# Numeric square terms moved into a packed scratch area of the weight staging buffer, with the Vector engine's per-tile order rearranged

A Trainium2 kernel in raw Bass, reviewed for correctness before it was run.

## The reference

~~~python
import numpy as np
import jax
import jax.numpy as jnp
def _softmax(x, axis=-1):
    return jax.nn.softmax(x, axis=axis)
def _gelu(x):
    return jax.nn.gelu(x, approximate=True)
def _silu(x):
    return jax.nn.silu(x)
def _sigmoid(x):
    return jax.nn.sigmoid(x)
def _layernorm(x, axis=-1, eps=1e-05):
    m = jnp.mean(x, axis=axis, keepdims=True)
    v = jnp.var(x, axis=axis, keepdims=True)
    return (x - m) / jnp.sqrt(v + eps)
def _scatter_add(tgt, idx, src, axis=0):
    return tgt.at[idx].add(src)
def _segment_sum(src, seg, n):
    return jax.ops.segment_sum(src, seg, n)
kernel_name = 'mk_rec_standalone_d1_rec_r8_3dcadc'
def setup_inputs(seed: int=0):
    np.random.seed(seed)
    _w = jnp.asarray
    def _rec_inputs():
        import jax
        import jax.numpy as jnp
        _rk = jax.random.key(seed)
        r_x_num = -0.00338568 + 1.0005 * jax.random.normal(jax.random.fold_in(_rk, 1), (1024, 13), jnp.float32)
        r_x_cat = jnp.stack([jax.random.randint(jax.random.fold_in(jax.random.fold_in(_rk, 2), 0), (1024,), 2, 12500, jnp.int32), jax.random.randint(jax.random.fold_in(jax.random.fold_in(_rk, 2), 1), (1024,), 1, 99999, jnp.int32), jax.random.randint(jax.random.fold_in(jax.random.fold_in(_rk, 2), 2), (1024,), 0, 12500, jnp.int32), jax.random.randint(jax.random.fold_in(jax.random.fold_in(_rk, 2), 3), (1024,), 5, 12500, jnp.int32), jax.random.randint(jax.random.fold_in(jax.random.fold_in(_rk, 2), 4), (1024,), 20, 99993, jnp.int32), jax.random.randint(jax.random.fold_in(jax.random.fold_in(_rk, 2), 5), (1024,), 0, 99993, jnp.int32), jax.random.randint(jax.random.fold_in(jax.random.fold_in(_rk, 2), 6), (1024,), 2, 99999, jnp.int32), jax.random.randint(jax.random.fold_in(jax.random.fold_in(_rk, 2), 7), (1024,), 2, 99995, jnp.int32), jax.random.randint(jax.random.fold_in(jax.random.fold_in(_rk, 2), 8), (1024,), 0, 99999, jnp.int32), jax.random.randint(jax.random.fold_in(jax.random.fold_in(_rk, 2), 9), (1024,), 2, 99986, jnp.int32), jax.random.randint(jax.random.fold_in(jax.random.fold_in(_rk, 2), 10), (1024,), 4, 99999, jnp.int32), jax.random.randint(jax.random.fold_in(jax.random.fold_in(_rk, 2), 11), (1024,), 15, 99999, jnp.int32), jax.random.randint(jax.random.fold_in(jax.random.fold_in(_rk, 2), 12), (1024,), 0, 99989, jnp.int32), jax.random.randint(jax.random.fold_in(jax.random.fold_in(_rk, 2), 13), (1024,), 5, 99990, jnp.int32), jax.random.randint(jax.random.fold_in(jax.random.fold_in(_rk, 2), 14), (1024,), 2, 99996, jnp.int32), jax.random.randint(jax.random.fold_in(jax.random.fold_in(_rk, 2), 15), (1024,), 3, 99994, jnp.int32), jax.random.randint(jax.random.fold_in(jax.random.fold_in(_rk, 2), 16), (1024,), 0, 99998, jnp.int32), jax.random.randint(jax.random.fold_in(jax.random.fold_in(_rk, 2), 17), (1024,), 13, 99998, jnp.int32), jax.random.randint(jax.random.fold_in(jax.random.fold_in(_rk, 2), 18), (1024,), 10, 12498, jnp.int32), jax.random.randint(jax.random.fold_in(jax.random.fold_in(_rk, 2), 19), (1024,), 0, 99999, jnp.int32), jax.random.randint(jax.random.fold_in(jax.random.fold_in(_rk, 2), 20), (1024,), 0, 99995, jnp.int32), jax.random.randint(jax.random.fold_in(jax.random.fold_in(_rk, 2), 21), (1024,), 1, 99998, jnp.int32), jax.random.randint(jax.random.fold_in(jax.random.fold_in(_rk, 2), 22), (1024,), 1, 99997, jnp.int32), jax.random.randint(jax.random.fold_in(jax.random.fold_in(_rk, 2), 23), (1024,), 2, 99989, jnp.int32), jax.random.randint(jax.random.fold_in(jax.random.fold_in(_rk, 2), 24), (1024,), 6, 12500, jnp.int32), jax.random.randint(jax.random.fold_in(jax.random.fold_in(_rk, 2), 25), (1024,), 2, 99995, jnp.int32)], axis=1)
        return (r_x_num, r_x_cat)
    r_x_num, r_x_cat = _rec_inputs()
    def _L0_rec_setup():
        import jax, jax.numpy as jnp
        import numpy as np
        B = 2048
        N_NUM = 13
        N_FIELDS = 26
        VOCAB = 12500
        K = 64
        HIDDEN = [1024, 512, 256]
        DEEP_IN = N_NUM + N_FIELDS * K
        key = jax.random.key(seed)
        ks = jax.random.split(key, 16)
        x_num = jax.random.normal(ks[0], (B, N_NUM), dtype=jnp.float32)
        x_cat = jax.random.randint(ks[1], (B, N_FIELDS), 0, VOCAB, dtype=jnp.int32)
        bias = jnp.zeros((1,), dtype=jnp.float32)
        w_num = jax.random.normal(ks[2], (N_NUM, 1), dtype=jnp.float32) * 0.1
        lin_cat = jax.random.normal(ks[3], (N_FIELDS, VOCAB, 1), dtype=jnp.float32) * 0.01
        v_num = jax.random.normal(ks[4], (N_NUM, K), dtype=jnp.float32) * 0.01
        v_cat = jax.random.normal(ks[5], (N_FIELDS, VOCAB, K), dtype=jnp.float32) * 0.01
        W1 = jax.random.normal(ks[6], (DEEP_IN, HIDDEN[0]), dtype=jnp.float32) * (1.0 / np.sqrt(DEEP_IN))
        b1 = jnp.zeros((HIDDEN[0],), dtype=jnp.float32)
        W2 = jax.random.normal(ks[7], (HIDDEN[0], HIDDEN[1]), dtype=jnp.float32) * (1.0 / np.sqrt(HIDDEN[0]))
        b2 = jnp.zeros((HIDDEN[1],), dtype=jnp.float32)
        W3 = jax.random.normal(ks[8], (HIDDEN[1], HIDDEN[2]), dtype=jnp.float32) * (1.0 / np.sqrt(HIDDEN[1]))
        b3 = jnp.zeros((HIDDEN[2],), dtype=jnp.float32)
        Wo = jax.random.normal(ks[9], (HIDDEN[2], 1), dtype=jnp.float32) * (1.0 / np.sqrt(HIDDEN[2]))
        bo = jnp.zeros((1,), dtype=jnp.float32)
        return {'x_num': x_num, 'x_cat': x_cat, 'bias': bias, 'w_num': w_num, 'lin_cat': lin_cat, 'v_num': v_num, 'v_cat': v_cat, 'W1': W1, 'b1': b1, 'W2': W2, 'b2': b2, 'W3': W3, 'b3': b3, 'Wo': Wo, 'bo': bo}
    _L0_rec_all = _L0_rec_setup()
    _L0_rec_in = {k: v for k, v in _L0_rec_all.items() if k in ('bias', 'w_num', 'lin_cat', 'v_num', 'v_cat', 'W1', 'b1', 'W2', 'b2', 'W3', 'b3', 'Wo', 'bo')}
    del _L0_rec_all
    return {'r_x_num': r_x_num, 'r_x_cat': r_x_cat, 'L0_rec_bias': _L0_rec_in['bias'], 'L0_rec_w_num': _L0_rec_in['w_num'], 'L0_rec_lin_cat': _L0_rec_in['lin_cat'], 'L0_rec_v_num': _L0_rec_in['v_num'], 'L0_rec_v_cat': _L0_rec_in['v_cat'], 'L0_rec_W1': _L0_rec_in['W1'], 'L0_rec_b1': _L0_rec_in['b1'], 'L0_rec_W2': _L0_rec_in['W2'], 'L0_rec_b2': _L0_rec_in['b2'], 'L0_rec_W3': _L0_rec_in['W3'], 'L0_rec_b3': _L0_rec_in['b3'], 'L0_rec_Wo': _L0_rec_in['Wo'], 'L0_rec_bo': _L0_rec_in['bo']}
def reference(r_x_num, r_x_cat, L0_rec_bias, L0_rec_w_num, L0_rec_lin_cat, L0_rec_v_num, L0_rec_v_cat, L0_rec_W1, L0_rec_b1, L0_rec_W2, L0_rec_b2, L0_rec_W3, L0_rec_b3, L0_rec_Wo, L0_rec_bo):
    import jax
    import jax.numpy as jnp
    def _L0_rec_ref(x_num, x_cat, bias, w_num, lin_cat, v_num, v_cat, W1, b1, W2, b2, W3, b3, Wo, bo):
        import jax, jax.numpy as jnp
        import numpy as np
        B = 2048
        N_NUM = 13
        N_FIELDS = 26
        VOCAB = 12500
        K = 64
        HIDDEN = [1024, 512, 256]
        DEEP_IN = N_NUM + N_FIELDS * K
        fid = jnp.arange(N_FIELDS)[None, :]
        lin = bias + x_num @ w_num + lin_cat[fid, x_cat].sum(axis=1)
        vn = x_num[:, :, None] * v_num[None, :, :]
        vc = v_cat[fid, x_cat]
        v = jnp.concatenate([vn, vc], axis=1)
        sum_v = v.sum(axis=1)
        interactions = 0.5 * (sum_v * sum_v - (v * v).sum(axis=1)).sum(axis=1, keepdims=True)
        deep_in = jnp.concatenate([x_num, vc.reshape(vc.shape[0], -1)], axis=1)
        h = jax.nn.relu(deep_in @ W1 + b1)
        h = jax.nn.relu(h @ W2 + b2)
        h = jax.nn.relu(h @ W3 + b3)
        deep_out = h @ Wo + bo
        return lin + interactions + deep_out
    y = _L0_rec_ref(r_x_num, r_x_cat, L0_rec_bias, L0_rec_w_num, L0_rec_lin_cat, L0_rec_v_num, L0_rec_v_cat, L0_rec_W1, L0_rec_b1, L0_rec_W2, L0_rec_b2, L0_rec_W3, L0_rec_b3, L0_rec_Wo, L0_rec_bo)
    return y
_drawn_inputs = setup_inputs
def setup_inputs(seed=0):
    import zlib
    import numpy as np
    out = dict(_drawn_inputs(seed))
    spreads = {'L0_rec_b1': (0.0, 0.1), 'L0_rec_b2': (0.0, 0.1), 'L0_rec_b3': (0.0, 0.1)}
    factors = {}
    for name, (base, spread) in spreads.items():
        noise = np.random.default_rng([zlib.crc32(name.encode()), seed]).standard_normal(out[name].shape)
        drawn = base * np.exp(spread * noise) if base else spread * noise
        out[name] = jnp.asarray(drawn.astype(out[name].dtype))
    for name, factor in factors.items():
        out[name] = (out[name] * factor).astype(out[name].dtype)
    return out
~~~

## The kernel before

This version passed the check below.

~~~python
from contextlib import ExitStack
import concourse.bass as bass
from concourse import mybir
F32 = mybir.dt.float32
F32R = mybir.dt.float32r
I32 = mybir.dt.int32
ALU = mybir.AluOpType
ACT = mybir.ActivationFunctionType
AX_X = mybir.AxisListType.X
P = 128
BATCH = 1024
TILES = BATCH // P
FIELDS = 26
VOCAB = 12500
K = 64
ROW = K + 1
PAIR = 2 * ROW
N_NUM = 13
H1, H2, H3 = 1024, 512, 256
BANK = 512
HALVES = H1 // BANK
KB = FIELDS // 2
GROUPS = (KB + 1) // 2
BLOCKS = [list(range(2 * g, min(2 * g + 2, KB))) for g in range(GROUPS)]
EARLY = 8
PART = 32
NUM_K = 3 * PART
C_FM = H1
FM_COLS = ROW + 1
NUM_COLS = C_FM + FM_COLS
Z_FM = H3
RAW_SLOTS = 4
W2_CHUNK = H1 // H2
W2_CHUNKS = (H1 // P) // W2_CHUNK
CHUNKS = KB + W2_CHUNKS + 1
IN_FLIGHT = 2
NUM_LOAD_AFTER = 8
SPLIT_BEFORE = [3, 5, 8, 10, 12, 14, 15, 16, 17, 18]
LATE_TURNS = (3, 4)
GATHERED = 16
def deepfm(nc, table, x_cat, x_num_rows, x_num, v_num, w_num, W1, W2, W3, vectors, out):
    with ExitStack() as ctx:
        def sb(name, shape, dt=F32):
            return ctx.enter_context(nc.sbuf_tensor(name, shape, dt))
        def sem(name):
            return ctx.enter_context(nc.semaphore(name))
        raw = sb("raw", [P, RAW_SLOTS * H1])
        w1_hi = sb("w1_hi", [P, KB, H1], F32R)
        w1_lo = sb("w1_lo", [P, KB, H1], F32R)
        w2_hi = sb("w2_hi", [P, H1 // P, H2], F32R)
        w2_lo = sb("w2_lo", [P, H1 // P, H2], F32R)
        w3_hi = sb("w3_hi", [P, H2 // P, H3], F32R)
        w3_lo = sb("w3_lo", [P, H2 // P, H3], F32R)
        wnum = sb("wnum", [NUM_K, NUM_COLS], F32R)
        vectors_all = sb("vectors_all", [P, H2 + 2 * H3])
        b2, b3, wo = (vectors_all[:, a:b] for a, b in ((0, H2), (H2, H2 + H3), (H2 + H3, H2 + 2 * H3)))
        num_sq = sb("num_sq", [P, TILES])
        ident = sb("ident", [P, P])
        cat = sb("cat", [P, TILES * FIELDS], I32)
        wrap = sb("wrap", [P, TILES * FIELDS], I32)
        first_row = sb("first_row", [P, TILES * FIELDS], I32)
        rows = [sb(f"rows{p}", [P, FIELDS], I32) for p in range(2)]
        emb = [sb(f"emb{p}", [P, FIELDS * ROW]) for p in range(2)]
        xnum = [sb(f"xnum{p}", [NUM_K, P]) for p in range(2)]
        xnum_r = [sb(f"xnum_r{p}", [NUM_K, P], F32R) for p in range(2)]
        x_hi = [sb(f"x_hi{s}", [P, 2 * P], F32R) for s in range(2)]
        x_lo = [sb(f"x_lo{s}", [P, 2 * P], F32R) for s in range(2)]
        h = sb("h", [P, H1 + H2])
        h1, h2 = h[:, 0:H1], h[:, H1:]
        hT_hi = [sb(f"hT_hi{s}", [P, BANK], F32R) for s in range(2)]
        hT_lo = [sb(f"hT_lo{s}", [P, BANK], F32R) for s in range(2)]
        pair_sum = sb("pair_sum", [P, PAIR])
        pair_rest = sb("pair_rest", [P, PAIR])
        emb_sum = sb("emb_sum", [P, ROW])
        emb_sq = sb("emb_sq", [P, 1])
        total = sb("total", [P, ROW])
        score = sb("score", [P, 4])
        y = sb("y", [P, TILES])
        vnum_all, vnum_sq = h[:, 0:N_NUM * K], h[:, N_NUM * K:N_NUM * ROW]
        xnum_rows = h[:, H1:H1 + TILES * N_NUM]
        wnum_raw = emb[1][0:NUM_K, 0:NUM_COLS]
        sq_out = raw[:, 0:KB * P]
        deep_in = raw[:, 2 * H1:2 * H1 + H3]
        deep_out = raw[:, 2 * H1 + H3:2 * H1 + 2 * H3]
        ssq_out = raw[:, 3 * H1:3 * H1 + K]
        acc = [[ctx.enter_context(nc.psum_tensor(f"acc{p}{h}", [P, BANK], F32)) for h in range(HALVES)]
               for p in range(2)]
        xT = [ctx.enter_context(nc.psum_tensor(f"xT{s}", [P, BANK], F32)) for s in range(2)]
        hT = ctx.enter_context(nc.psum_tensor("hT", [P, BANK], F32))
        Z = ctx.enter_context(nc.psum_tensor("Z", [P, BANK], F32))
        cat_loaded = sem("cat_loaded")
        wnum_loaded = sem("wnum_loaded")
        vectors_loaded = sem("vectors_loaded")
        chunk_loaded = [sem(f"chunk_loaded{s}") for s in range(RAW_SLOTS)]
        xnum_loaded = [sem(f"xnum_loaded{p}") for p in range(2)]
        gathered = [[sem(f"gathered{p}{g}") for g in range(GROUPS)] for p in range(2)]
        gather_open = sem("gather_open")
        stored = sem("stored")
        first_row_ready = sem("first_row_ready")
        ident_zero = sem("ident_zero")
        ident_ready = sem("ident_ready")
        rows_step = sem("rows_step")
        rows_ready = sem("rows_ready")
        wnum_round = sem("wnum_round")
        wnum_ready = sem("wnum_ready")
        num_loaded = sem("num_loaded")
        num_step = sem("num_step")
        num_sq_ready = sem("num_sq_ready")
        w_hi_ready = sem("w_hi_ready")
        w_lo_ready = sem("w_lo_ready")
        xnum_round = sem("xnum_round")
        xnum_ready = sem("xnum_ready")
        x_turned = sem("x_turned")
        x_hi_ready = sem("x_hi_ready")
        x_lo_ready = sem("x_lo_ready")
        x_used = sem("x_used")
        acc_done = [sem(f"acc_done{h}") for h in range(HALVES)]
        h1_taken = [sem(f"h1_taken{h}") for h in range(HALVES)]
        h_turned = sem("h_turned")
        h_hi_ready = sem("h_hi_ready")
        h_lo_ready = sem("h_lo_ready")
        l2_done = sem("l2_done")
        h2_taken = sem("h2_taken")
        l3_done = sem("l3_done")
        fm_done = sem("fm_done")
        z_free = sem("z_free")
        pairs_summed = sem("pairs_summed")
        sum_done = sem("sum_done")
        sq_done = sem("sq_done")
        squares_ready = sem("squares_ready")
        deep_done = sem("deep_done")
        total_ready = sem("total_ready")
        ssq_ready = sem("ssq_ready")
        inter_ready = sem("inter_ready")
        y_ready = sem("y_ready")
        def slot(p, g):
            return (p * GROUPS + g) % 2
        def group_no(t, g):
            return t * GROUPS + g
        def pairs(p, k0, k1):
            return emb[p][:, :].rearrange("b (k e) -> b k e", e=PAIR)[:, k0:k1, :]
        def chunk_slot(j):
            return j % RAW_SLOTS
        def chunk_raw(j):
            return raw[:, chunk_slot(j) * H1:(chunk_slot(j) + 1) * H1]
        def chunk_split(j):
            if j < KB:
                return w1_hi[:, j, :], w1_lo[:, j, :]
            if j < KB + W2_CHUNKS:
                b = (j - KB) * W2_CHUNK
                return [w[:, b:b + W2_CHUNK, :].rearrange("p b n -> p (b n)") for w in (w2_hi, w2_lo)]
            return [w[:, :, :].rearrange("p b n -> p (b n)") for w in (w3_hi, w3_lo)]
        def chunks_before(n):
            return range(SPLIT_BEFORE[n - 1] if n else 0, SPLIT_BEFORE[n]) if n < len(SPLIT_BEFORE) else []
        block = ctx.enter_context(nc.Block())
        @block.sync
        def _(sp):
            sp.dma_start(cat[:, :], x_cat).then_inc(cat_loaded, 16)
            def load_xnum(t, p):
                sp.dma_start(xnum[p][:, :], x_num[:, bass.ds(t * P, P)]).then_inc(xnum_loaded[p], 16)
            def load_chunk(j):
                if j >= IN_FLIGHT:
                    sp.wait_ge(chunk_loaded[chunk_slot(j - IN_FLIGHT)], 16 * ((j - IN_FLIGHT) // RAW_SLOTS + 1))
                if j >= RAW_SLOTS:
                    sp.wait_ge(w_lo_ready, j - RAW_SLOTS + 1)
                if j < KB:
                    src = W1[j * P:(j + 1) * P, :]
                    dst = chunk_raw(j)
                elif j < KB + W2_CHUNKS:
                    b = (j - KB) * W2_CHUNK
                    src = W2.rearrange("(b p) n -> p b n", p=P)[:, b:b + W2_CHUNK, :]
                    dst = chunk_raw(j).rearrange("p (b n) -> p b n", n=H2)
                else:
                    src = W3.rearrange("(b p) n -> p b n", p=P)
                    dst = chunk_raw(j).rearrange("p (b n) -> p b n", n=H3)
                sp.dma_start(dst, src).then_inc(chunk_loaded[chunk_slot(j)], 16)
            sp.dma_start(wnum_raw, w_num).then_inc(wnum_loaded, 16)
            load_xnum(0, 0)
            for j in range(RAW_SLOTS):
                load_chunk(j)
            load_xnum(1, 1)
            for j in range(RAW_SLOTS, CHUNKS):
                load_chunk(j)
                if j == NUM_LOAD_AFTER:
                    sp.dma_start(vnum_all, v_num.to_broadcast((P, N_NUM * K))).then_inc(num_loaded, 16)
                    sp.dma_start(xnum_rows, x_num_rows).then_inc(num_loaded, 16)
            sp.dma_start(vectors_all[:, :], vectors.to_broadcast((P, H2 + 2 * H3))).then_inc(vectors_loaded, 16)
            with sp.Fori(0, (TILES - 2) // 2) as i:
                for p in range(2):
                    sp.wait_ge(xnum_ready, 2 * i + p + 1)
                    load_xnum(2 * i + p + 2, p)
            sp.wait_ge(y_ready, TILES)
            sp.dma_start(out, y[:, :]).then_inc(stored, 16)
            sp.wait_ge(stored, 16)
        @block.gpsimd
        def _(pool):
            pool.iota(first_row[:, :].rearrange("p (t f) -> p t f", f=FIELDS),
                      pattern=[[0, TILES], [VOCAB, FIELDS]], base=0, channel_multiplier=0).then_inc(first_row_ready, 1)
            pool.memset(ident[:, :], 0.0).then_inc(ident_zero, 1)
            pool.wait_ge(ident_zero, 1)
            pool.affine_select(out=ident[:, :], in_=ident[:, :], compare_op=ALU.not_equal, fill=1.0, base=0,
                               pattern=[[-1, P]], channel_multiplier=1).then_inc(ident_ready, 1)
            def gather(t, p):
                pool.wait_ge(rows_ready, t + 1)
                pool.sem_inc(gather_open, 1)
                for f in range(FIELDS):
                    pool.indirect_dma_start(
                        emb[p][:, f * ROW:(f + 1) * ROW], None, table,
                        bass.IndirectOffsetOnAxis(ap=rows[p][:, f:f + 1], axis=0),
                    ).then_inc(gathered[p][f // 4], GATHERED)
            gather(0, 0)
            pool.wait_ge(wnum_ready, 1)
            gather(1, 1)
            with pool.Fori(0, (TILES - 2) // 2) as i:
                for p in range(2):
                    pool.wait_ge(x_turned, group_no(2 * i + p + 1, 0))
                    pool.wait_ge(sum_done, 2 * i + p + 1)
                    pool.wait_ge(sq_done, 2 * i + p + 1)
                    gather(2 * i + p + 2, p)
        @block.tensor
        def _(pe):
            def turn_x(t, p, g, use):
                pe.wait_ge(gathered[p][g], 2 * len(BLOCKS[g]) * GATHERED * use)
                for n, k in enumerate(BLOCKS[g]):
                    mm = pe.transpose(xT[slot(p, g)][:, n * P:(n + 1) * P], pairs(p, k, k + 1)[:, 0, 1:1 + P],
                                      ident[:, :])
                mm.then_inc(x_turned, 1)
            def layer1_num(t, p, h):
                pe.wait_ge(xnum_ready, t + 1)
                pe.matmul(acc[p][h][:, :], xnum_r[p][:, :], wnum[:, h * BANK:(h + 1) * BANK],
                          start=True, stop=False)
            def layer1(t, p, g, split_waits=False, between=None, late=False):
                s, last = slot(p, g), g == GROUPS - 1
                pe.wait_ge(x_hi_ready, group_no(t, g) + 1)
                for h in range(HALVES):
                    cols = slice(h * BANK, (h + 1) * BANK)
                    for n, k in enumerate(BLOCKS[g]):
                        if split_waits and h == 0:
                            pe.wait_ge(w_lo_ready, k + 1)
                        xh = x_hi[s][:, n * P:(n + 1) * P]
                        pe.matmul(acc[p][h][:, :], xh, w1_hi[:, k, cols], start=False, stop=False)
                        pe.matmul(acc[p][h][:, :], xh, w1_lo[:, k, cols], start=False, stop=False)
                    if h == 0:
                        pe.wait_ge(x_lo_ready, group_no(t, g) + 1)
                    elif between and late:
                        between()
                    for n, k in enumerate(BLOCKS[g]):
                        mm = pe.matmul(acc[p][h][:, :], x_lo[s][:, n * P:(n + 1) * P], w1_hi[:, k, cols],
                                       start=False, stop=last and k == BLOCKS[g][-1])
                    if last:
                        mm.then_inc(acc_done[h], 1)
                    if h == 0 and between and not late:
                        between()
                if not last:
                    mm.then_inc(x_used, 1)
            def turn_h1(t, half, bank):
                pe.wait_ge(h1_taken[half], t + 1)
                for n in range(BANK // P):
                    mm = pe.transpose(bank[:, n * P:(n + 1) * P], h1[:, half * BANK + n * P:half * BANK + (n + 1) * P],
                                      ident[:, :])
                mm.then_inc(h_turned, 1)
            def layer2(t, ks, bank, c0=0, c1=H2, between=None):
                for k in ks:
                    half, n = divmod(k, BANK // P)
                    if k % W2_CHUNK == 0 or k == ks[0]:
                        pe.wait_ge(w_lo_ready, KB + k // W2_CHUNK + 1)
                    if n == 0 or k == ks[0]:
                        pe.wait_ge(h_hi_ready, 3 * t + half + 1)
                    hh = hT_hi[half][:, n * P:(n + 1) * P]
                    pe.matmul(bank[:, 0:c1 - c0], hh, w2_hi[:, k, c0:c1], start=(k == 0), stop=False)
                    pe.matmul(bank[:, 0:c1 - c0], hh, w2_lo[:, k, c0:c1], start=False, stop=False)
                if between:
                    between()
                for k in ks:
                    half, n = divmod(k, BANK // P)
                    if n == 0 or k == ks[0]:
                        pe.wait_ge(h_lo_ready, 3 * t + half + 1)
                    mm = pe.matmul(bank[:, 0:c1 - c0], hT_lo[half][:, n * P:(n + 1) * P], w2_hi[:, k, c0:c1],
                                   start=False, stop=(k == H1 // P - 1))
                if ks[-1] == H1 // P - 1:
                    mm.then_inc(l2_done, 1)
            def turn_h2(taken, bank, c0=0, c1=H2):
                pe.wait_ge(h2_taken, taken)
                for n in range((c1 - c0) // P):
                    mm = pe.transpose(bank[:, n * P:(n + 1) * P], h2[:, c0 + n * P:c0 + (n + 1) * P], ident[:, :])
                mm.then_inc(h_turned, 1)
            def fm_numeric(t, p, bank):
                pe.matmul(bank[:, Z_FM:Z_FM + FM_COLS], xnum_r[p][:, :], wnum[:, C_FM:C_FM + FM_COLS],
                          start=True, stop=True).then_inc(fm_done, 1)
            def layer3(split, ks, hi, lo, bank, between=None):
                pe.wait_ge(h_hi_ready, split)
                for n, k in enumerate(ks):
                    pe.matmul(bank[:, 0:H3], hi[:, n * P:(n + 1) * P], w3_hi[:, k, :], start=(k == 0), stop=False)
                    pe.matmul(bank[:, 0:H3], hi[:, n * P:(n + 1) * P], w3_lo[:, k, :], start=False, stop=False)
                if between:
                    between()
                pe.wait_ge(h_lo_ready, split)
                for n, k in enumerate(ks):
                    mm = pe.matmul(bank[:, 0:H3], lo[:, n * P:(n + 1) * P], w3_hi[:, k, :], start=False,
                                   stop=(k == H2 // P - 1))
                if ks[-1] == H2 // P - 1:
                    mm.then_inc(l3_done, 1)
            def tile(t, p, use, first=False):
                if first:
                    turn_x(t, p, 0, use)
                    pe.wait_ge(wnum_ready, 1)
                layer1_num(t, p, 0)
                if not first:
                    turn_h1(t - 1, 0, hT)
                layer1_num(t, p, 1)
                if not first:
                    turn_h1(t - 1, 1, xT[slot(p, 1)])
                    pe.wait_ge(z_free, t)
                    layer2(t - 1, [0, 1, 2], Z, between=lambda: turn_x(t, p, 0, use))
                for g in range(GROUPS):
                    if not first:
                        if g == 0:
                            layer2(t - 1, [3, 4, 5], Z)
                        if g == 1:
                            layer2(t - 1, [6, 7], Z)
                        if g == 2:
                            turn_h2(t, hT)
                        if g == 3:
                            fm_numeric(t - 1, 1 - p, Z)
                            pe.wait_ge(w_lo_ready, CHUNKS)
                            layer3(3 * t, range(H2 // P), hT_hi[0], hT_lo[0], Z)
                    if g == GROUPS - 1:
                        layer1(t, p, g, first)
                    else:
                        layer1(t, p, g, first, lambda: turn_x(t, p, g + 1, use), late=first and g in LATE_TURNS)
            pe.wait_ge(ident_ready, 1)
            tile(0, 0, 1, first=True)
            with pe.Fori(0, (TILES - 2) // 2) as i:
                tile(2 * i + 1, 1, i + 1)
                tile(2 * i + 2, 0, i + 2)
            t, p = TILES - 1, (TILES - 1) % 2
            tile(t, p, TILES // 2)
            turn_h1(t, 0, hT)
            fm_numeric(t, p, acc[1 - p][1])
            turn_h1(t, 1, xT[0])
            layer2(t, range(H1 // P), acc[1 - p][0], 0, H2 // 2)
            layer2(t, range(H1 // P // 2), acc[p][0], H2 // 2, H2)
            turn_h2(t + 1, xT[1], 0, H2 // 2)
            layer2(t, range(H1 // P // 2, H1 // P), acc[p][0], H2 // 2, H2)
            pe.wait_ge(z_free, t + 1)
            layer3(3 * (t + 1), [0, 1], x_hi[0], x_lo[0], Z, between=lambda: turn_h2(t + 2, hT, H2 // 2, H2))
            layer3(3 * (t + 1) + 1, [2, 3], x_hi[1], x_lo[1], Z)
        @block.scalar
        def _(act):
            def split_hi(j):
                act.wait_ge(chunk_loaded[chunk_slot(j)], 16 * (j // RAW_SLOTS + 1))
                act.activation(chunk_split(j)[0], chunk_raw(j), ACT.Copy).then_inc(w_hi_ready, 1)
            def x_part(t, p, g, first=False):
                s, n = slot(p, g), len(BLOCKS[g]) * P
                act.wait_ge(x_turned, group_no(t, g) + 1)
                if g >= 2:
                    act.wait_ge(x_used, x_uses(t, g - 2))
                elif not first:
                    if g == 0:
                        act.wait_ge(x_used, x_uses(t - 1, GROUPS - 2))
                    else:
                        act.wait_ge(acc_done[1], t)
                act.activation(x_hi[s][:, 0:n], xT[s][:, 0:n], ACT.Copy).then_inc(x_hi_ready, 1)
            def x_uses(t, g):
                return t * (GROUPS - 1) + g + 1
            def take_h1(t, p):
                act.wait_ge(acc_done[0], t + 1)
                act.activation(h1[:, 0:BANK], acc[p][0][:, :], ACT.Copy).then_inc(h1_taken[0], 1)
            def h_part(turned, bank, hi):
                act.wait_ge(h_turned, turned)
                act.activation(hi, bank, ACT.Relu).then_inc(h_hi_ready, 1)
            def squares(p):
                act.activation(sq_out.rearrange("b (k e) -> b k e", e=P), pairs(p, 0, KB)[:, :, 1:1 + P],
                               ACT.Square, accum_out=emb_sq[:, :]).then_inc(sq_done, 1)
            def tile(t, p, first=False):
                def split_chunks(n):
                    if first:
                        for j in chunks_before(GROUPS + n):
                            split_hi(j)
                if first:
                    act.wait_ge(num_sq_ready, 1)
                take_h1(t - 1, 1 - p)
                h_part(3 * t - 2, hT[:, :], hT_hi[0][:, :])
                h_part(3 * t - 1, xT[slot(p, 1)][:, :], hT_hi[1][:, :])
                split_chunks(0)
                x_part(t, p, 0)
                split_chunks(1)
                x_part(t, p, 1)
                split_chunks(2)
                x_part(t, p, 2)
                h_part(3 * t, hT[:, :], hT_hi[0][:, :])
                split_chunks(3)
                x_part(t, p, 3)
                if first:
                    act.wait_ge(w_lo_ready, CHUNKS)
                else:
                    act.wait_ge(squares_ready, t - 1)
                squares(1 - p)
                x_part(t, p, 4)
                x_part(t, p, 5)
                x_part(t, p, 6)
            act.wait_ge(wnum_loaded, 16)
            act.activation(wnum[:, :], wnum_raw, ACT.Copy).then_inc(wnum_round, 1)
            for g in range(GROUPS):
                for j in chunks_before(g):
                    split_hi(j)
                x_part(0, 0, g, first=True)
            tile(1, 1, first=True)
            with act.Fori(0, (TILES - 2) // 2) as i:
                for p in range(2):
                    tile(2 * i + 2 + p, p)
            t, p = TILES - 1, (TILES - 1) % 2
            take_h1(t, p)
            h_part(3 * t + 1, hT[:, :], hT_hi[0][:, :])
            h_part(3 * t + 2, xT[0][:, :], hT_hi[1][:, :])
            act.wait_ge(squares_ready, t)
            squares(p)
            for half in range(2):
                h_part(3 * t + 3 + half, [xT[1], hT][half][:, 0:H2 // 2], x_hi[half][:, :])
        @block.vector
        def _(dve):
            def row_numbers(a, b, out, done, n):
                dve.tensor_scalar(wrap[:, a:b], cat[:, a:b], 0.0, float(VOCAB), ALU.is_lt,
                                  ALU.mult).then_inc(rows_step, 1)
                dve.wait_ge(rows_step, 2 * n + 1)
                dve.scalar_tensor_tensor(out=cat[:, a:b], in0=cat[:, a:b], scalar=float(VOCAB - 1), in1=wrap[:, a:b],
                                         op0=ALU.min, op1=ALU.add).then_inc(rows_step, 1)
                dve.wait_ge(rows_step, 2 * n + 2)
                dve.scalar_tensor_tensor(out=out, in0=cat[:, a:b], scalar=0.0, in1=first_row[:, a:b],
                                         op0=ALU.max, op1=ALU.add).then_inc(done, 1)
            def split_wnum():
                dve.wait_ge(wnum_loaded, 16)
                dve.wait_ge(wnum_round, 1)
                dve.tensor_tensor(wnum[2 * PART:NUM_K, :], wnum_raw[2 * PART:NUM_K, :],
                                  wnum[2 * PART:NUM_K, :].bitcast(F32), ALU.subtract).then_inc(wnum_ready, 1)
            def split_xnum(t, p, use):
                dve.wait_ge(xnum_loaded[p], 16 * use)
                dve.tensor_copy(xnum_r[p][:, :], xnum[p][:, :]).then_inc(xnum_round, 1)
                dve.wait_ge(xnum_round, t + 1)
                dve.tensor_tensor(xnum_r[p][PART:2 * PART, :], xnum[p][PART:2 * PART, :],
                                  xnum_r[p][PART:2 * PART, :].bitcast(F32), ALU.subtract).then_inc(xnum_ready, 1)
            def square_numbers():
                x = xnum_rows.rearrange("p (t f) -> p t f", f=N_NUM)
                dve.wait_ge(num_loaded, 32)
                dve.tensor_tensor(vnum_all, vnum_all, vnum_all, ALU.mult).then_inc(num_step, 1)
                dve.tensor_tensor(xnum_rows, xnum_rows, xnum_rows, ALU.mult).then_inc(num_step, 1)
                dve.wait_ge(num_step, 2)
                dve.tensor_reduce(vnum_sq, vnum_all.rearrange("p (f k) -> p f k", k=K), AX_X,
                                  ALU.add).then_inc(num_step, 1)
                dve.wait_ge(num_step, 3)
                dve.tensor_tensor(x, x, vnum_sq.unsqueeze(1).to_broadcast((P, TILES, N_NUM)),
                                  ALU.mult).then_inc(num_step, 1)
                dve.wait_ge(num_step, 4)
                dve.tensor_reduce(num_sq[:, :], x, AX_X, ALU.add).then_inc(num_sq_ready, 1)
            def split_lo(j):
                hi, lo = chunk_split(j)
                dve.wait_ge(w_hi_ready, j + 1)
                dve.tensor_tensor(lo, chunk_raw(j), hi.bitcast(F32), ALU.subtract).then_inc(w_lo_ready, 1)
            def take_rows(t, p):
                dve.tensor_copy(rows[p][:, :], cat[:, bass.ds(t * FIELDS, FIELDS)]).then_inc(rows_ready, 1)
            def x_part(t, p, g):
                s, n = slot(p, g), len(BLOCKS[g]) * P
                dve.wait_ge(x_hi_ready, group_no(t, g) + 1)
                dve.tensor_tensor(x_lo[s][:, 0:n], xT[s][:, 0:n], x_hi[s][:, 0:n].bitcast(F32),
                                  ALU.subtract).then_inc(x_lo_ready, 1)
            def take_h1(t, p):
                dve.wait_ge(acc_done[1], t + 1)
                dve.tensor_copy(h1[:, BANK:H1], acc[p][1][:, :]).then_inc(h1_taken[1], 1)
            def take_h2(l2, bank, c0=0, c1=H2):
                dve.wait_ge(l2_done, l2)
                dve.tensor_tensor(h2[:, c0:c1], bank[:, 0:c1 - c0], b2[:, c0:c1], ALU.add).then_inc(h2_taken, 1)
            def h_part(split, bank, hi, lo):
                dve.wait_ge(h_hi_ready, split)
                dve.scalar_tensor_tensor(out=lo, in0=bank, scalar=0.0, in1=hi.bitcast(F32),
                                         op0=ALU.max, op1=ALU.subtract).then_inc(h_lo_ready, 1)
            def sum_pairs(p, k0, k1, out):
                dve.tensor_reduce(out[:, :], pairs(p, k0, k1).rearrange("b k e -> b e k"), AX_X,
                                  ALU.add).then_inc(pairs_summed, 1)
            def sum_halves(n):
                dve.wait_ge(pairs_summed, n)
                dve.tensor_tensor(emb_sum[:, 0:K], pair_sum[:, 1:1 + K], pair_sum[:, 1 + K:1 + 2 * K], ALU.add)
                dve.tensor_tensor(emb_sum[:, K:ROW], pair_sum[:, 0:1], pair_sum[:, PAIR - 1:PAIR],
                                  ALU.add).then_inc(sum_done, 1)
            def fm_read(t, bank):
                dve.wait_ge(fm_done, t + 1)
                dve.wait_ge(sum_done, t + 1)
                dve.tensor_tensor(total[:, :], emb_sum[:, :], bank[:, Z_FM:Z_FM + ROW], ALU.add).then_inc(total_ready, 1)
                dve.wait_ge(sq_done, t + 1)
                dve.tensor_tensor(score[:, 2:3], num_sq[:, bass.ds(t, 1)], emb_sq[:, :],
                                  ALU.add).then_inc(squares_ready, 1)
            def deep_read(t):
                dve.wait_ge(l3_done, t + 1)
                dve.tensor_tensor(deep_in, Z[:, 0:H3], b3, ALU.add).then_inc(z_free, 1)
            def fm_score(t):
                dve.wait_ge(total_ready, t + 1)
                dve.scalar_tensor_tensor(out=ssq_out, in0=total[:, 0:K], scalar=1.0, in1=total[:, 0:K], op0=ALU.mult,
                                         op1=ALU.mult, accum_out=score[:, 0:1]).then_inc(ssq_ready, 1)
                dve.wait_ge(squares_ready, t + 1)
                dve.wait_ge(ssq_ready, t + 1)
                dve.tensor_scalar(score[:, 3:4], score[:, 0:1], score[:, 2:3], 0.5, ALU.subtract,
                                  ALU.mult).then_inc(inter_ready, 1)
            def deep_score(t):
                dve.wait_ge(z_free, t + 2)
                dve.scalar_tensor_tensor(out=deep_out, in0=deep_in, scalar=0.0, in1=wo, op0=ALU.max,
                                         op1=ALU.mult, accum_out=score[:, 1:2]).then_inc(deep_done, 1)
                dve.wait_ge(deep_done, t + 1)
                dve.wait_ge(inter_ready, t + 1)
                dve.scalar_tensor_tensor(out=y[:, bass.ds(t, 1)], in0=score[:, 3:4], scalar=total[:, K:ROW],
                                         in1=score[:, 1:2], op0=ALU.add, op1=ALU.add).then_inc(y_ready, 1)
            def tile(t, p, use, first=False):
                staging = not isinstance(use, int) or use > 0
                def split_chunks(n):
                    if first:
                        for j in chunks_before(GROUPS + n):
                            split_lo(j)
                take_h1(t - 1, 1 - p)
                h_part(3 * t - 2, hT[:, :], hT_hi[0][:, :], hT_lo[0][:, :])
                h_part(3 * t - 1, xT[slot(p, 1)][:, :], hT_hi[1][:, :], hT_lo[1][:, :])
                split_chunks(0)
                x_part(t, p, 0)
                split_chunks(1)
                x_part(t, p, 1)
                split_chunks(2)
                if first:
                    dve.wait_ge(vectors_loaded, 16)
                take_h2(t, Z)
                x_part(t, p, 2)
                h_part(3 * t, hT[:, :], hT_hi[0][:, :], hT_lo[0][:, :])
                split_chunks(3)
                x_part(t, p, 3)
                sum_pairs(1 - p, 0, KB, pair_sum)
                sum_halves(t)
                x_part(t, p, 4)
                fm_read(t - 1, Z)
                deep_read(t - 1)
                fm_score(t - 1)
                deep_score(t - 1)
                x_part(t, p, 5)
                if staging:
                    stage_next(t + 1, 1 - p, use)
                else:
                    sum_pairs(p, 0, EARLY, pair_sum)
                x_part(t, p, 6)
            def stage_next(t, p, use):
                dve.wait_ge(l3_done, t - 1)
                split_xnum(t, p, use)
            dve.wait_ge(cat_loaded, 16)
            dve.wait_ge(first_row_ready, 1)
            row_numbers(0, FIELDS, rows[0][:, :], rows_ready, 0)
            row_numbers(FIELDS, TILES * FIELDS, cat[:, FIELDS:], rows_step, 1)
            dve.wait_ge(rows_step, 5)
            take_rows(1, 1)
            split_wnum()
            split_xnum(0, 0, 1)
            for g in range(GROUPS):
                for j in chunks_before(g):
                    split_lo(j)
                if g == 4:
                    square_numbers()
                if g == GROUPS - 1:
                    split_xnum(1, 1, 1)
                x_part(0, 0, g)
            dve.memset(score[:, :], 0.0).then_inc(z_free, 1)
            take_rows(2, 0)
            tile(1, 1, 2, first=True)
            with dve.Fori(0, (TILES - 4) // 2) as i:
                for p in range(2):
                    t = 2 * i + 2 + p
                    take_rows(t + 1, 1 - p)
                    tile(t, p, i + 2 + p)
            t = TILES - 2
            take_rows(t + 1, 1)
            tile(t, 0, TILES // 2)
            t, p = TILES - 1, (TILES - 1) % 2
            tile(t, p, 0)
            take_h1(t, p)
            h_part(3 * t + 1, hT[:, :], hT_hi[0][:, :], hT_lo[0][:, :])
            h_part(3 * t + 2, xT[0][:, :], hT_hi[1][:, :], hT_lo[1][:, :])
            sum_pairs(p, EARLY, KB, pair_rest)
            dve.wait_ge(pairs_summed, t + 2)
            dve.tensor_tensor(pair_sum[:, :], pair_sum[:, :], pair_rest[:, :], ALU.add).then_inc(pairs_summed, 1)
            sum_halves(t + 3)
            fm_read(t, acc[1 - p][1])
            fm_score(t)
            for half in range(2):
                take_h2(t + 1 + half, [acc[1 - p][0], acc[p][0]][half], half * H2 // 2, (half + 1) * H2 // 2)
                h_part(3 * t + 3 + half, [xT[1], hT][half][:, 0:H2 // 2], x_hi[half][:, :], x_lo[half][:, :])
            deep_read(t)
            deep_score(t)
def kernel(r_x_num, r_x_cat, L0_rec_bias, L0_rec_w_num, L0_rec_lin_cat, L0_rec_v_num, L0_rec_v_cat, L0_rec_W1,
           L0_rec_b1, L0_rec_W2, L0_rec_b2, L0_rec_W3, L0_rec_b3, L0_rec_Wo, L0_rec_bo):
    import numpy as np
    import concourse.bacc as bacc
    from concourse.bass_utils import run_bass_kernel_spmd as run
    table = np.empty((FIELDS, VOCAB, ROW), np.float32)
    table[0::2, :, 0:1], table[0::2, :, 1:] = np.asarray(L0_rec_lin_cat)[0::2], np.asarray(L0_rec_v_cat)[0::2]
    table[1::2, :, :K], table[1::2, :, K:] = np.asarray(L0_rec_v_cat)[1::2], np.asarray(L0_rec_lin_cat)[1::2]
    table = table.reshape(FIELDS * VOCAB, ROW)
    x_part = np.zeros((PART, BATCH), np.float32)
    x_part[:N_NUM] = np.asarray(r_x_num).reshape(P, TILES, N_NUM).transpose(2, 1, 0).reshape(N_NUM, BATCH)
    x_part[N_NUM:N_NUM + 2] = 1.0
    w_part = np.zeros((PART, NUM_COLS), np.float32)
    w_part[:N_NUM, :H1] = np.asarray(L0_rec_W1)[:N_NUM]
    w_part[N_NUM, :H1] = np.asarray(L0_rec_b1)
    w_part[:N_NUM, C_FM:C_FM + K] = np.asarray(L0_rec_v_num)
    w_part[:N_NUM, C_FM + K] = np.asarray(L0_rec_w_num)[:, 0]
    w_part[N_NUM, C_FM + K] = np.asarray(L0_rec_bias)[0]
    w_part[N_NUM + 1, C_FM + K] = np.asarray(L0_rec_bo)[0]
    arrays = {
        "table": table,
        "x_cat": np.asarray(r_x_cat).reshape(P, TILES * FIELDS),
        "x_num_rows": np.asarray(r_x_num).reshape(P, TILES * N_NUM),
        "x_num": np.concatenate([x_part] * 3),
        "v_num": np.asarray(L0_rec_v_num).reshape(1, N_NUM * K),
        "w_num": np.concatenate([w_part] * 3),
        "W1": np.asarray(L0_rec_W1)[N_NUM:],
        "W2": np.asarray(L0_rec_W2),
        "W3": np.asarray(L0_rec_W3),
        "vectors": np.concatenate([np.asarray(a).reshape(-1) for a in (L0_rec_b2, L0_rec_b3, L0_rec_Wo)]).reshape(1, -1),
    }
    nc = bacc.Bacc("TRN2", target_bir_lowering=False, num_devices=1)
    arrays = {f"in_{name}": np.ascontiguousarray(a) for name, a in arrays.items()}
    args = [nc.dram_tensor(name, a.shape, mybir.dt.from_np(a.dtype), kind="ExternalInput").ap()
            for name, a in arrays.items()]
    out = nc.dram_tensor("out", (P, TILES), F32, kind="ExternalOutput").ap()
    deepfm(nc, *args, out)
    return run(nc, [arrays], core_ids=[0]).results[0]["out"].reshape(BATCH, 1)
~~~

## The change

The change stops borrowing `h` for the numeric square terms and packs all scratch views one after another in `raw`, which is free once all weight chunks are split. The numeric operands are loaded after the last split, squared during tile 1, and guarded by `num_step` where `num_sq` is read, so ScalarE no longer waits for them. Group 5's low part now comes before the FM and deep scoring, so that TensorE gets it sooner. The last tile's early pair sum moves forward as well.

~~~diff
--- before.py
+++ after.py
@@ -33,9 +33,8 @@
 W2_CHUNK = H1 // H2
 W2_CHUNKS = (H1 // P) // W2_CHUNK
 CHUNKS = KB + W2_CHUNKS + 1
 IN_FLIGHT = 2
-NUM_LOAD_AFTER = 8
 SPLIT_BEFORE = [3, 5, 8, 10, 12, 14, 15, 16, 17, 18]
 LATE_TURNS = (3, 4)
 GATHERED = 16
 def deepfm(nc, table, x_cat, x_num_rows, x_num, v_num, w_num, W1, W2, W3, vectors, out):
@@ -75,15 +74,17 @@
         emb_sq = sb("emb_sq", [P, 1])
         total = sb("total", [P, ROW])
         score = sb("score", [P, 4])
         y = sb("y", [P, TILES])
-        vnum_all, vnum_sq = h[:, 0:N_NUM * K], h[:, N_NUM * K:N_NUM * ROW]
-        xnum_rows = h[:, H1:H1 + TILES * N_NUM]
         wnum_raw = emb[1][0:NUM_K, 0:NUM_COLS]
-        sq_out = raw[:, 0:KB * P]
-        deep_in = raw[:, 2 * H1:2 * H1 + H3]
-        deep_out = raw[:, 2 * H1 + H3:2 * H1 + 2 * H3]
-        ssq_out = raw[:, 3 * H1:3 * H1 + K]
+        scratch = {}
+        at = 0
+        for name, size in (("sq_out", KB * P), ("deep_in", H3), ("deep_out", H3), ("ssq_out", K),
+                           ("vnum_all", N_NUM * K), ("vnum_sq", N_NUM), ("xnum_rows", TILES * N_NUM)):
+            scratch[name] = raw[:, at:at + size]
+            at += size
+        sq_out, deep_in, deep_out, ssq_out = (scratch[n] for n in ("sq_out", "deep_in", "deep_out", "ssq_out"))
+        vnum_all, vnum_sq, xnum_rows = (scratch[n] for n in ("vnum_all", "vnum_sq", "xnum_rows"))
         acc = [[ctx.enter_context(nc.psum_tensor(f"acc{p}{h}", [P, BANK], F32)) for h in range(HALVES)]
                for p in range(2)]
         xT = [ctx.enter_context(nc.psum_tensor(f"xT{s}", [P, BANK], F32)) for s in range(2)]
         hT = ctx.enter_context(nc.psum_tensor("hT", [P, BANK], F32))
@@ -104,9 +105,8 @@
         wnum_round = sem("wnum_round")
         wnum_ready = sem("wnum_ready")
         num_loaded = sem("num_loaded")
         num_step = sem("num_step")
-        num_sq_ready = sem("num_sq_ready")
         w_hi_ready = sem("w_hi_ready")
         w_lo_ready = sem("w_lo_ready")
         xnum_round = sem("xnum_round")
         xnum_ready = sem("xnum_ready")
@@ -180,12 +180,12 @@
                 load_chunk(j)
             load_xnum(1, 1)
             for j in range(RAW_SLOTS, CHUNKS):
                 load_chunk(j)
-                if j == NUM_LOAD_AFTER:
-                    sp.dma_start(vnum_all, v_num.to_broadcast((P, N_NUM * K))).then_inc(num_loaded, 16)
-                    sp.dma_start(xnum_rows, x_num_rows).then_inc(num_loaded, 16)
             sp.dma_start(vectors_all[:, :], vectors.to_broadcast((P, H2 + 2 * H3))).then_inc(vectors_loaded, 16)
+            sp.wait_ge(w_lo_ready, CHUNKS)
+            sp.dma_start(vnum_all, v_num.to_broadcast((P, N_NUM * K))).then_inc(num_loaded, 16)
+            sp.dma_start(xnum_rows, x_num_rows).then_inc(num_loaded, 16)
             with sp.Fori(0, (TILES - 2) // 2) as i:
                 for p in range(2):
                     sp.wait_ge(xnum_ready, 2 * i + p + 1)
                     load_xnum(2 * i + p + 2, p)
@@ -376,10 +376,8 @@
                 def split_chunks(n):
                     if first:
                         for j in chunks_before(GROUPS + n):
                             split_hi(j)
-                if first:
-                    act.wait_ge(num_sq_ready, 1)
                 take_h1(t - 1, 1 - p)
                 h_part(3 * t - 2, hT[:, :], hT_hi[0][:, :])
                 h_part(3 * t - 1, xT[slot(p, 1)][:, :], hT_hi[1][:, :])
                 split_chunks(0)
@@ -450,9 +448,9 @@
                 dve.wait_ge(num_step, 3)
                 dve.tensor_tensor(x, x, vnum_sq.unsqueeze(1).to_broadcast((P, TILES, N_NUM)),
                                   ALU.mult).then_inc(num_step, 1)
                 dve.wait_ge(num_step, 4)
-                dve.tensor_reduce(num_sq[:, :], x, AX_X, ALU.add).then_inc(num_sq_ready, 1)
+                dve.tensor_reduce(num_sq[:, :], x, AX_X, ALU.add).then_inc(num_step, 1)
             def split_lo(j):
                 hi, lo = chunk_split(j)
                 dve.wait_ge(w_hi_ready, j + 1)
                 dve.tensor_tensor(lo, chunk_raw(j), hi.bitcast(F32), ALU.subtract).then_inc(w_lo_ready, 1)
@@ -484,8 +482,9 @@
             def fm_read(t, bank):
                 dve.wait_ge(fm_done, t + 1)
                 dve.wait_ge(sum_done, t + 1)
                 dve.tensor_tensor(total[:, :], emb_sum[:, :], bank[:, Z_FM:Z_FM + ROW], ALU.add).then_inc(total_ready, 1)
+                dve.wait_ge(num_step, 5)
                 dve.wait_ge(sq_done, t + 1)
                 dve.tensor_tensor(score[:, 2:3], num_sq[:, bass.ds(t, 1)], emb_sq[:, :],
                                   ALU.add).then_inc(squares_ready, 1)
             def deep_read(t):
@@ -530,17 +529,19 @@
                 x_part(t, p, 3)
                 sum_pairs(1 - p, 0, KB, pair_sum)
                 sum_halves(t)
                 x_part(t, p, 4)
+                if first:
+                    square_numbers()
+                if not staging:
+                    sum_pairs(p, 0, EARLY, pair_sum)
+                x_part(t, p, 5)
                 fm_read(t - 1, Z)
                 deep_read(t - 1)
                 fm_score(t - 1)
                 deep_score(t - 1)
-                x_part(t, p, 5)
                 if staging:
                     stage_next(t + 1, 1 - p, use)
-                else:
-                    sum_pairs(p, 0, EARLY, pair_sum)
                 x_part(t, p, 6)
             def stage_next(t, p, use):
                 dve.wait_ge(l3_done, t - 1)
                 split_xnum(t, p, use)
@@ -554,10 +555,8 @@
             split_xnum(0, 0, 1)
             for g in range(GROUPS):
                 for j in chunks_before(g):
                     split_lo(j)
-                if g == 4:
-                    square_numbers()
                 if g == GROUPS - 1:
                     split_xnum(1, 1, 1)
                 x_part(0, 0, g)
             dve.memset(score[:, :], 0.0).then_inc(z_free, 1)
~~~

## The check

The check is the build for the chip, then a run in the instruction-level simulator with its race detector on. The run must end, and the outputs must be finite and agree with the reference within bounds. The ways it can end:

A. it passes
B. a data race: two accesses to the same memory (SBUF, PSUM or DRAM) that nothing orders, a PSUM bank conflict among them
C. a semaphore race: a wait that different increments can meet, or an increment or clear that is not ordered with a wait and can change what the wait sees
D. deadlock or hang: instructions wait on each other for ever, whether the build finds the cycle, the simulator stops, or the run times out
E. NaN or inf turns up in an output or on the way
F. wrong values: finite, but they differ from the reference by more than the check allows
G. a read of memory that was never written or still holds another tile's data, or an access out of bounds
H. the build refuses the kernel: no space, an operand or instruction that the hardware rules do not allow, or a check of the builder such as low-precision accumulation
I. the chip stops the program with an error

## The review, before the run

**Scratch layout.** The views end at 1664 (`sq_out`), 1920 (`deep_in`), 2176 (`deep_out`), 2240 (`ssq_out`), 3072 (`vnum_all`), 3085 (`vnum_sq`) and 3189 (`xnum_rows`). `raw` has 4096 columns and the views are disjoint, so this is safe.

**Scratch against weight chunks.** There are 13 + 4 + 1 = 18 chunks. DVE's split of chunk 17 is in `split_chunks(2)` of tile 1.
- SP now runs `sp.wait_ge(w_lo_ready, CHUNKS)` before its two loads. Each `split_lo` waited for `w_hi_ready`, so a count of 18 also covers ScalarE's reads.
- `deep_in` now overlaps slot 1, which held chunk 17. `deep_read(0)` waits for `l3_done`, and PE reaches layer 3 only after `pe.wait_ge(w_lo_ready, CHUNKS)`. This is ordered.
- `squares` keeps its own wait for 18 in tile 1.

**Deadlock.** The new SP wait comes after every chunk and `vectors`. DVE reaches 18 without needing anything issued later by SP. `square_numbers` then waits for `num_loaded` 32, from two loads of 16. `load_xnum(2, 0)` is needed only at the end of tile 1. No cycle found.

**Counts.** `num_step` gets 2 + 1 + 1 + 1 = 5 increments, and `fm_read` waits for 5. No use of `num_sq_ready` is left. `pairs_summed` gives 7 from the tiles, 8 after the early sum, 9 after the rest and 10 after the add. These match waits `t`, `t + 2` = 9 and `t + 3` = 10.

**Bank Z.** `fm_read` now follows `x_part(t, p, 5)`. That part depends on a transpose issued after layer 3, so PE is finished with Z. `deep_read` still raises `z_free` before the next tile's layer 2. PE's tail wait for 8 is met by 1 + 7.

**xT and x_hi.** PE still waits for `x_lo_ready` of each group before the bank is turned again, and ScalarE still waits for `x_used`. Putting group 5 earlier does not alter either.

**total, score and emb_sq.** Their next writers run after `x_part(t, p, 6)` has gone through `acc_done[1]`, or after `squares_ready`. These are ordered.

**Early sum's input.** Pairs 0 to 7 are fields 0 to 15, gather groups 0 to 3. `x_part(7, 1, 4)` depends on PE's waits for groups 0 to 4, so the data has landed.

**Early sum's output: the least trusted place.** In tile 7, `sum_pairs(1 - p, 0, KB, pair_sum)` is followed by `sum_halves(7)`. Its two `tensor_tensor` instructions read `pair_sum`, and the second raises `sum_done` to 7.

Previously DVE passed `dve.wait_ge(sum_done, t + 1)` inside `fm_read(6)` before the early sum overwrote `pair_sum`. Now `if not staging: sum_pairs(p, 0, EARLY, pair_sum)` comes before `fm_read`. Only `x_part(7, 1, 4)` stands between the reads and the new write.

That part waits for `x_hi_ready` of group 4. The chain runs back through ScalarE and `x_turned` to PE's wait for `x_lo_ready` of group 3, which DVE issued before `sum_halves`. Nothing in it shows that the reads of `pair_sum` are complete. The write-after-read therefore has program order on one engine and no semaphore.

The staging tiles are safe, because the next write of `pair_sum` there follows `fm_read`'s wait.

On silicon the values are probably right: the queue is in order and one instruction separates the two. The Trainium skill's VectorE page documents the missing fence for read-after-write only. The verdict depends on whether the detector accepts program order for write-after-read. The earlier version contains no such DVE pair without a semaphore path, so it does not settle the question.

**Numerics and rules.** The operations, dtypes and broadcast shapes of the square terms are unchanged. No new partition starts or PSUM operands appear.

Chances: A 0.42, B 0.50, C 0.01, D 0.02, E 0.01, F 0.02, G 0.01, H 0.01, I 0.00.

Forecast: B

## The result

The version failed with a data race.

~~~text
RaceCondition: Single-core race (core 0)
WRITE(pair_sum) without proper synchronization with prior op READ(pair_sum) which is DVE instruction #204, but this WRITE is only synchronized with DVE instructions through #203.
Prior Instruction I-2017 : DVE TensorTensor wait:S[pairs_summed]>=7 out=[dt.float32@emb_sum_set:[[65, 128], [1, 64]]] in=[dt.float32@pair_sum_set+1:[[130, 128], [1, 64]], dt.float32@pair_sum_set+65:[[130, 128], [1, 64]]] op=AluOpType.add 
Current Instruction I-2021 : DVE TensorReduce out=[dt.float32@pair_sum_set:[[130, 128], [1, 130]]] in=[dt.float32@emb1_set:[[1690, 128], [1, 130], [130, 8]]] op=AluOpType.add axis=AxisListType.X  update:S[pairs_summed]++1
~~~

## The repair

A later version passed the same check. Against the failing version:

~~~diff
--- before.py
+++ after.py
@@ -533,6 +533,7 @@
                 if first:
                     square_numbers()
                 if not staging:
+                    dve.wait_ge(sum_done, t)
                     sum_pairs(p, 0, EARLY, pair_sum)
                 x_part(t, p, 5)
                 fm_read(t - 1, Z)
~~~

## Why

**The fault.** In tile 7, DVE overwrites `pair_sum` while nothing but program order places that write after the earlier reads of it.

In each tile, `sum_pairs(1 - p, 0, KB, pair_sum)` fills `pair_sum`. `sum_halves(t)` then reads it with two `tensor_tensor` instructions. The first reads columns 1 to 128 and carries no increment. The second reads columns 0 and 129 and ends in `.then_inc(sum_done, 1)`. So the first sign that the reads are over is `sum_done` reaching `t`.

Before the change, the last tile ran `sum_halves(t)`, `x_part(t, p, 4)`, then `fm_read(t - 1, Z)`. That function holds `dve.wait_ge(sum_done, t + 1)`, which for `t - 1` = 6 is a wait for 7. The early sum came only after it. The change placed `sum_pairs(p, 0, EARLY, pair_sum)` ahead of `fm_read`, so the write no longer had that wait in front of it.

**How the message arises.**
- The prior instruction waits for `S[pairs_summed]>=7`. Tiles 1 to 7 each raise `pairs_summed` once before `sum_halves`, so 7 is tile 7. Its inputs at offsets 1 and 65, 64 columns each, are the first `tensor_tensor`.
- The current instruction reduces `emb1_set` over 8 pairs of 130 columns. That is `pairs(1, 0, EARLY)`, the early sum of tile 7.
- "Only synchronized with DVE instructions through #203" fits the wait for `pairs_summed`, which covers the `sum_pairs` reduction just before #204. The log does not print #203, so this identification is read from the code order.

`x_part(7, 1, 4)` lies between read and write but does not help. It waits for `x_hi_ready` 7·7 + 4 + 1 = 54. That chain goes back through `x_turned` to PE's wait for `x_lo_ready` of group 3, which DVE raised before `sum_pairs`.

**The repair.** The single added line, `dve.wait_ge(sum_done, t)`, stands directly before the early sum. With `t` = 7 it is met by the second instruction of `sum_halves(7)`, the seventh increment of `sum_done`. The later version passed, so the check accepts this wait as covering the first read too, although only the second instruction increments.

The line waits for the completion of the second read, which follows the first in one in-order queue, so it cures the fault and does not merely silence the report. It cannot deadlock: the increment comes from DVE's own earlier instruction. The wait inside `fm_read` stays and is already met by then in that tile.

**Unrelated lines.** The scratch layout in `raw`, SP's wait for `w_lo_ready`, the move of `square_numbers` and `dve.wait_ge(num_step, 5)` are untouched by the repair and passed with it. Tiles 1 to 6 were not affected, since the next write of `pair_sum` there still follows `fm_read`.

**Not settled.** The runs do not show whether the unsynchronised version would compute wrong numbers. Keeping the early sum after `fm_read` should also pass, but that was not run with the other changes.

## On a chip

Harm on a chip is unlikely but not shown either way. The Trainium skill's "VectorE: DVE Perf Modes" page measures stale data for a same-engine read after a write with no semaphore, and reports that one intervening DVE operation removed it; it gives no measurement for a write that follows another instruction's read. By the code, two DVE instructions separate the reported read from the write on one in-order engine, so the demonstrated objection is the checker's.

## The review in hindsight

The review was right. The deciding step was to follow `pair_sum` in tile 7 and see that the old order had `dve.wait_ge(sum_done, t + 1)` before the early sum, while in the new order "Only `x_part(7, 1, 4)` stands between the reads and the new write". It then traced that part's wait back to `x_lo_ready` of group 3 and found that it predates `sum_halves`. The tool named the same pair of accesses.

One detail was loose. The phrase "one instruction separates the two" holds for the second read of `sum_halves`. The read the tool reported is the first, which has two instructions after it before the write.

The forecast kept 0.42 for a pass because it was open whether the detector accepts program order for a write after a read. The run settles that: in this check it does not.

## What to carry to other kernels

When an instruction moves earlier within one engine's stream, list the waits it used to follow and ask which buffer reuse each of them protected, including waits that sit inside another helper function. Here the check refused a write after a read on the same Vector engine that had program order and an unrelated instruction between the two but no semaphore path; the path it accepted came from a later instruction of that engine than the reported read. Check a special case in the last trip separately, since the regular trips can stay ordered while it loses its wait.
